# A change to a kernel

A Trainium2 kernel in raw Bass. Each change is traced through the code before it is run; then its result is given, and at the end why.

## The inputs

From the reference program:

~~~python
kernel_name = 'mk_vit_tower_d1_tok_img768_r4_9559c4'
~~~

The reference program's inputs, by name, type and shape:

~~~text
x: float32 [64, 4, 96, 96]
L0_tok_ln1_g: float32 [4096]
L0_tok_ln1_b: float32 [4096]
L0_tok_W_proj: float32 [4096, 192]
L0_tok_b_proj: float32 [192]
L0_tok_ln2_g: float32 [192]
L0_tok_ln2_b: float32 [192]
L0_attn_Wq: float32 [192, 384]
L0_attn_Wk: float32 [192, 384]
L0_attn_Wv: float32 [192, 192]
L0_attn_lambda_p: float32 [12, 1, 1]
L0_attn_Wo: float32 [192, 192]
L0_attn_bo: float32 [192]
L0_ffn_w_fc: float32 [768, 192]
L0_ffn_b_fc: float32 [768]
L0_ffn_w_proj: float32 [192, 768]
L0_ffn_b_proj: float32 [192]
L0_ffn_alpha_e: float32 [3]
L0_ffn_alpha_r: float32 [3]
~~~

## The kernel

This version passes the check below.

~~~python
from contextlib import ExitStack
import concourse.bass as bass
from concourse import mybir
F32 = mybir.dt.float32
F32R = mybir.dt.float32r
ALU = mybir.AluOpType
ACT = mybir.ActivationFunctionType
AX_X = mybir.AxisListType.X
P = 128
PATCH = 32
CH = 4
D1 = CH * PATCH * PATCH
HID = 192
EPS = 1e-5
EMBED = (96, 144, 192)
RATIO = (2, 3, 4)
FF = 768
def vit_block(nc, x, ln1_g, ln1_b, W_proj, b_proj, ln2_g, ln2_b, Wq, Wk, Wv, lambda_p, Wo, bo,
              w_fc, b_fc, w_out, b_out, alpha_e, alpha_r, out):
    B, _, IMG, _ = x.shape
    SIDE = IMG // PATCH
    NTOK = SIDE * SIDE
    BH = 32
    HALVES = B // BH
    TILES = HALVES * SIDE
    TT = SIDE * BH
    HEADS = lambda_p.shape[0]
    DH = HID // HEADS
    HQ = P // BH
    HPG = HEADS // HQ
    GW = HPG * DH
    G5 = 5
    KC = 8
    SLOTS = 4
    NK = D1 // P
    WC = 8
    NC = NK // KC
    NWC = NK // WC
    YW = 2 * HID + 2
    LO = HID + 2
    KH = HID // 2
    SSQ = 400
    MT = FF // P
    HT = SIDE * TT
    SCALE = float(DH) ** -0.5
    XW = TT + 2
    PIECE = SIDE * NTOK * GW
    PIECES = [[(0, 3, 0, 3)], [(3, 3, 0, 6), (0, 3, 3, 3)], [(6, 3, 0, 9), (0, 6, 6, 3)]]
    SCORES = [[(p, m, m == 1) for p in PIECES[i] for m in range(2)] for i in range(SIDE)]
    SCORES += [[(p, m, True) for p in PIECES[0] for m in range(2)],
               [(PIECES[1][0], 0, False), (PIECES[1][0], 1, True), (PIECES[1][1], 0, True), (PIECES[1][1], 1, True)],
               [(PIECES[2][1], 0, False), (PIECES[2][0], 0, True), (PIECES[2][0], 1, True), (PIECES[2][1], 1, True)]]
    GIVEN = [sum(g for _, _, g in tile) for tile in SCORES]
    BEFORE = (sum(GIVEN[:SIDE + 1]), sum(GIVEN) + SIDE - 1)
    EARLY = sum(GIVEN[:SIDE])
    VAR, STD, RSTD, MEAN = 10, 13, 16, 20
    PARTS = [("out", 0), ("out", 1), ("out", 2), ("bias",), ("fc", 0, range(0, 4)), ("fc", 0, range(4, MT)),
             ("fc", 1, range(0, 4)), ("fc", 1, range(4, MT))]
    OUTS = 4
    ctx = ExitStack()
    with ctx:
        def sb(name, shape, dt=F32):
            return ctx.enter_context(nc.sbuf_tensor(name, shape, dt))
        def sem(name):
            return ctx.enter_context(nc.semaphore(name))
        xn = sb("xn", [P, 2, PATCH * IMG])
        xT = sb("xT", [P, SLOTS, KC * TT])
        xh = sb("xh", [P, SLOTS, KC, XW], F32R)
        xl = sb("xl", [P, SLOTS, KC, XW], F32R)
        wraw = sb("wraw", [P, NK, HID])
        whl = sb("whl", [P, NK, YW], F32R)
        squares = sb("squares", [P, PATCH * PATCH])
        oT = squares[:, 0:2 * NTOK * BH].rearrange("p (k n b) -> p k n b", k=2, n=NTOK)
        ssq = sb("ssq", [P, TILES * SIDE])
        rows = sb("rows", [NK, 2, P])
        rows2 = sb("rows2", [NK, 2, P])
        gb = sb("gb", [P, 2, NK])
        ident = sb("ident", [P, P])
        sel = sb("sel", [P, BH])
        ones = sb("ones", [P, TT])
        colsum = sb("colsum", [TT, HID])
        bias1 = sb("bias1", [TT, HID])
        bc = sb("bc", [TT, 5, HID])
        st = sb("st", [TT, 32])
        t1 = sb("t1", [TT, HID])
        t2 = sb("t2", [TT, HID])
        h0 = sb("h0", [TT, TILES, HID])
        hn = sb("hn", [TT, SIDE, HID])
        hT = sb("hT", [KH, 2, TT])
        wqkv = sb("wqkv", [KH, 2, G5 * HID])
        wo = sb("wo", [P, 2, HID])
        qkv = sb("qkv", [TT, HQ * G5 * GW])
        at = [sb(f"at{i}", [P, NTOK, G5 * GW]) for i in range(HALVES)]
        vc = sb("vc", [P, NTOK, GW])
        warm = sb("warm", [P, 2])
        pr = sb("pr", [P, 2, NTOK * NTOK * HPG])
        mx = sb("mx", [P, 2 * NTOK, HPG])
        lam = sb("lam", [P, 2, HPG])
        oc = sb("oc", [P, NTOK, GW])
        hT2 = sb("hT2", [KH, 2, HT])
        w0T = sb("w0T", [KH, 2, FF])
        w1T = sb("w1T", [P, MT, HID])
        brow = sb("brow", [MT, P])
        b0 = sb("b0", [P, MT])
        al = sb("al", [P, 6])
        msk = sb("msk", [P, 3, 3, MT])
        cf = sb("cf", [P, 3, MT])
        cb = sb("cb", [P, 3])
        flat = wraw[:, :, :].rearrange("p a b -> p (a b)")
        prod = flat[:, 0:PIECE]
        pprod = [flat[:, (1 + i) * PIECE:(2 + i) * PIECE] for i in range(2)]
        xTflat = xT[:, :, :].rearrange("p a b -> p (a b)")
        parts = whl[:, :, :].rearrange("p a b -> p (a b)")
        cut = [0]
        def part(rows, blocks, width):
            a = cut[0]
            cut[0] += blocks * width
            return parts[0:rows, a:a + blocks * width].rearrange("p (k f) -> p k f", k=blocks)
        w1p = [part(P, MT, HID) for _ in range(2)]
        gp = [part(P, MT, HT) for _ in range(2)]
        assert cut[0] <= NK * YW
        pprod += [xTflat[:, i * PIECE:(i + 1) * PIECE] for i in range(2)]
        csrow = at[1][TT:TT + 1, 0, 0:HID]
        sc0 = 3 * PIECE
        SW = 2 * NTOK * NTOK * HPG
        sc = [flat[:, sc0 + i * SW:sc0 + (i + 1) * SW].rearrange("p (a s) -> p a s", a=2) for i in range(HALVES)]
        wfc = xn[:, 0, 0:MT * HID].rearrange("p (t e) -> p t e", t=MT)
        wpj = xn[0:KH, 0, MT * HID:MT * HID + 2 * FF].rearrange("p (k h) -> p k h", k=2)
        gT = xn[:, 1, 0:MT * HT].rearrange("p (m t) -> p m t", m=MT)
        ps = ctx.enter_context(nc.psum_tensor("ps", [P, 8, 512], F32))
        Y = [ps[:, 0, :], ps[:, 1, :]]
        QK = [ps[:, 2, :], ps[:, 3, :]]
        TR = ps[:, 4, :]
        WOB = [ps[:, 5, :], ps[:, 7, :], ps[:, 6, :]]
        TRB = [TR[:, 0:HID], ps[:, 0, 0:HID], ps[:, 1, 0:HID]]
        PB, PSM = ps[:, 7, :], ps[:, 6, :]
        PREP = [ps[:, 5, :], ps[:, 6, :], ps[:, 7, :]]
        OTB = [ps[:, 0, :], ps[:, 1, :], ps[:, 4, :]]
        rows_in, w_in = sem("rows_in"), [sem(f"w_in{c}") for c in range(NWC)]
        x_in = [sem(f"x_in{i}") for i in range(2)]
        bc_in, wqkv_in, wo_in, ffn_in = sem("bc_in"), sem("wqkv_in"), sem("wo_in"), sem("ffn_in")
        small_in = sem("small_in")
        at_in = [sem(f"at_in{i}") for i in range(HALVES)]
        out_done = sem("out_done")
        zeroed, ident_ok, sel_ok, ones_ok, msk_ok = (sem("zeroed"), sem("ident_ok"), sem("sel_ok"),
                                                     sem("ones_ok"), sem("msk_ok"))
        rows_ok = sem("rows_ok")
        rowsT_ok, gb_ok, betaW_ok = sem("rowsT_ok"), sem("gb_ok"), sem("betaW_ok")
        wg_ok, wh_ok, wl_ok = sem("wg_ok"), sem("wh_ok"), sem("wl_ok")
        whd_ok, bias_ok = sem("whd_ok"), sem("bias_ok")
        w1h_ok, ffw_ok, gh_ok, gl_ok = sem("w1h_ok"), sem("ffw_ok"), sem("gh_ok"), sem("gl_ok")
        xT_ok, xh_ok, xl_ok, sq_ok = sem("xT_ok"), sem("xh_ok"), sem("xl_ok"), sem("sq_ok")
        chunk_done, y_ok, y_read = sem("chunk_done"), sem("y_ok"), sem("y_read")
        var_ok, std_ok = sem("var_ok"), sem("std_ok")
        hn_ok, tr_ok, hT_ok, qkv_ps_ok, qkv_ok = (sem("hn_ok"), sem("tr_ok"), sem("hT_ok"),
                                                  sem("qkv_ps_ok"), sem("qkv_ok"))
        sc_ok, exp_ok, oc_ok, oT_ps_ok, oT_ok = (sem("sc_ok"), sem("exp_ok"), sem("oc_ok"),
                                                 sem("oT_ps_ok"), sem("oT_ok"))
        wo_ps_ok, h1_ok = sem("wo_ps_ok"), sem("h1_ok")
        hn2_ok, tr2_ok, hT2_ok = sem("hn2_ok"), sem("tr2_ok"), sem("hT2_ok")
        fc_ok, gelu_ok, pj_ok, res_ok = sem("fc_ok"), sem("gelu_ok"), sem("pj_ok"), sem("res_ok")
        prep_ps, prep_sb, wsc_ok, w1_ok, b0_ok = (sem("prep_ps"), sem("prep_sb"), sem("wsc_ok"),
                                                  sem("w1_ok"), sem("b0_ok"))
        lam_ok, cf_ok, fb_ok, bo_ok, fbadd_ok = (sem("lam_ok"), sem("cf_ok"), sem("fb_ok"),
                                                 sem("bo_ok"), sem("fbadd_ok"))
        wlp_ok, x1s_ok, cs_ok, csb_ok, zero_ok = (sem("wlp_ok"), sem("x1s_ok"), sem("cs_ok"), sem("csb_ok"),
                                                  sem("zero_ok"))
        pprod_ok, pprod_used, mix_ok, heads_out = sem("pprod_ok"), sem("pprod_used"), sem("mix_ok"), sem("heads_out")
        dve_step, act_step, pool_step = sem("dve_step"), sem("act_step"), sem("pool_step")
        heads_dram = nc.dram_tensor("heads_dram", (HALVES, HQ, BH, NTOK, G5 * GW), F32, kind="Internal").ap()
        block = ctx.enter_context(nc.Block())
        def load_x(eng, t):
            half, hrow = t // SIDE, t % SIDE
            eng.dma_start(xn[:, t % 2, :],
                          x[half * BH:(half + 1) * BH, :, hrow * PATCH:(hrow + 1) * PATCH, :]
                          .rearrange("b c p v -> c b (p v)")).then_inc(x_in[t % 2], 16)
        def load_w(eng, k):
            wv = W_proj.rearrange("(p q c) n -> c q p n", q=PATCH, c=CH)
            for c in range(CH):
                eng.dma_start(wraw[c * PATCH:(c + 1) * PATCH, k * WC:(k + 1) * WC, :],
                              wv[c, :, k * WC:(k + 1) * WC, :]).then_inc(w_in[k], 16)
        def qk(half, m, n0, nn, m0, mm):
            a, shape = at[half], [P, nn, mm, GW]
            return (a[:, n0:n0 + nn, m * GW:(m + 1) * GW].unsqueeze(2).to_broadcast(shape),
                    a[:, m0:m0 + mm, (2 + m) * GW:(3 + m) * GW].unsqueeze(1).to_broadcast(shape))
        def buffer_of(i):
            return i % 2 if i < EARLY else (i - EARLY + 2) % 4
        def last_of(i):
            return max([j for j in range(i) if buffer_of(j) == buffer_of(i)], default=-1)
        def pv(half, i):
            shape = [P, SIDE, NTOK * HPG, DH]
            return (pr[:, 0, :].rearrange("p (n a) -> p n a", n=NTOK)[:, SIDE * i:SIDE * (i + 1)].unsqueeze(3)
                    .to_broadcast(shape),
                    vc[:, :, :].rearrange("p m (h d) -> p (m h) d", d=DH).unsqueeze(1).to_broadcast(shape))
        @block.sync
        def _(sp):
            sp.dma_start(rows[:, 0, :], ln1_g.rearrange("(p k) -> p k", k=P)).then_inc(rows_in, 16)
            sp.dma_start(rows[:, 1, :], ln1_b.rearrange("(p k) -> p k", k=P)).then_inc(rows_in, 16)
            load_w(sp, 0)
            load_w(sp, 1)
            load_x(sp, 0)
            load_w(sp, 2)
            load_w(sp, 3)
            load_x(sp, 1)
            for i, v in enumerate((b_proj, ln2_g, ln2_b, bo, b_out)):
                sp.dma_start(bc[:, i, :], v.partition_broadcast(TT)).then_inc(bc_in, 16)
            for kt in range(2):
                for w, a, n in ((Wq, 0, 2 * HID), (Wk, 2 * HID, 2 * HID), (Wv, 4 * HID, HID)):
                    sp.dma_start(wqkv[:, kt, a:a + n], w[kt * KH:(kt + 1) * KH, :]).then_inc(wqkv_in, 16)
            sp.wait_ge(zero_ok, 1)
            for g in range(HQ):
                a = 64 * (g % 2)
                sp.dma_start(wo[a:a + GW, g // 2, :], Wo[g * GW:(g + 1) * GW, :]).then_inc(wo_in, 16)
            sp.dma_start(al[:, 0:3], alpha_e.partition_broadcast(P)).then_inc(small_in, 16)
            sp.dma_start(al[:, 3:6], alpha_r.partition_broadcast(P)).then_inc(small_in, 16)
            for g in range(HQ):
                sp.dma_start(lam[g * BH:(g + 1) * BH, 0, :],
                             lambda_p[g * HPG:(g + 1) * HPG, 0, 0].partition_broadcast(BH)).then_inc(small_in, 16)
            sp.dma_start(brow[:, :], b_fc.rearrange("(t p) -> t p", p=P)).then_inc(small_in, 16)
            def send_heads(t):
                half, n0 = t // SIDE, (t % SIDE) * SIDE
                sp.wait_ge(qkv_ok, t + 1)
                for w in range(SIDE):
                    sp.dma_start(heads_dram[half, :, :, n0 + w, :].rearrange("g b e -> b g e"),
                                 qkv[w * BH:(w + 1) * BH, :].rearrange("b (g e) -> b g e", g=HQ))\
                        .then_inc(heads_out, 16)
                sp.wait_ge(heads_out, 16 * SIDE * (t + 1))
                sp.dma_start(at[half][:, n0:n0 + SIDE, :],
                             heads_dram[half, :, :, n0:n0 + SIDE, :].rearrange("g b n e -> (g b) n e"))\
                    .then_inc(at_in[half], 16)
            def slot_free(t):
                sp.wait_ge(xT_ok, NC * (t + 1))
                sp.wait_ge(sq_ok, SIDE * (t + 1))
            for t in range(2, TILES):
                slot_free(t - 2)
                load_x(sp, t)
                if t >= 4:
                    send_heads(t - 4)
            slot_free(TILES - 2)
            sp.dma_start(wfc, w_fc.rearrange("(t p) e -> p t e", p=P)).then_inc(ffn_in, 16)
            sp.dma_start(wpj, w_out.rearrange("(k e) h -> e k h", k=2)).then_inc(ffn_in, 16)
            for t in range(TILES - 4, TILES):
                send_heads(t)
            for t in range(TILES):
                sp.wait_ge(res_ok, t + 1)
                half, hrow = t // SIDE, t % SIDE
                sp.dma_start(out[half * BH:(half + 1) * BH, hrow * SIDE:(hrow + 1) * SIDE, :]
                             .rearrange("b w e -> w b e"),
                             h0[:, t, :]).then_inc(out_done, 16)
            sp.wait_ge(out_done, 16 * TILES)
        @block.gpsimd
        def _(pool):
            pool.memset(ident[:, :], 0.0).then_inc(zeroed, 1)
            pool.wait_ge(zeroed, 1)
            pool.affine_select(out=ident[:, :], in_=ident[:, :], compare_op=ALU.not_equal, fill=1.0, base=0,
                               pattern=[[-1, P]], channel_multiplier=1).then_inc(ident_ok, 1)
            pool.memset(msk[:, :, :, :], 1.0).then_inc(zeroed, 1)
            pool.wait_ge(zeroed, 2)
            for i, e in enumerate(EMBED):
                for j, r in enumerate(RATIO):
                    pool.affine_select(out=msk[:, i, j, :], in_=msk[:, i, j, :], compare_op=ALU.is_gt, fill=0.0,
                                       base=r * e, pattern=[[-P, MT]], channel_multiplier=-1).then_inc(msk_ok, 1)
            def low_x(t, *kcs):
                for kc in kcs or range(NC):
                    pool.wait_ge(xh_ok, NC * t + kc + 1)
                    pool.tensor_tensor(xl[:, kc, :, 0:TT], xT[:, kc, :].rearrange("p (k t) -> p k t", t=TT),
                                       xh[:, kc, :, 0:TT].bitcast(F32), ALU.subtract).then_inc(xl_ok, 1)
            items = [0]
            def item(out, in0, in1):
                i = items[0]
                items[0] += 1
                if last_of(i) >= 0:
                    pool.wait_ge(pprod_used, last_of(i) + 1)
                pool.tensor_tensor(out(pprod[buffer_of(i)]), in0, in1, ALU.mult).then_inc(pprod_ok, 1)
            def scores(t):
                half = t // SIDE
                pool.wait_ge(at_in[half], 16 * (t % SIDE + 1))
                for (n0, nn, m0, mm), m, given in SCORES[t]:
                    if given:
                        item(lambda b: b[:, 0:nn * mm * GW].rearrange("p (n m e) -> p n m e", n=nn, m=mm),
                             *qk(half, m, n0, nn, m0, mm))
            def values(half):
                pool.wait_ge(mix_ok, half + 1)
                for i in range(1, SIDE):
                    item(lambda b: b.rearrange("p (n a d) -> p n a d", n=SIDE, d=DH), *pv(half, i))
            chunk = slice(WC, 2 * WC)
            gw = at[0][:, :, :].rearrange("p n e -> p (n e)")[:, 0:WC * HID].rearrange("p (k e) -> p k e", k=WC)
            pool.wait_ge(gb_ok, 1)
            pool.wait_ge(w_in[1], 16 * CH)
            pool.tensor_tensor(gw, wraw[:, chunk, :], gb[:, 0, chunk].unsqueeze(2).to_broadcast([P, WC, HID]),
                               ALU.mult).then_inc(wg_ok, 1)
            pool.wait_ge(wg_ok, 1)
            pool.wait_ge(wh_ok, 2 * WC)
            pool.tensor_tensor(whl[:, chunk, LO:YW], gw, whl[:, chunk, 0:HID].bitcast(F32),
                               ALU.subtract).then_inc(wlp_ok, 1)
            low_x(0)
            low_x(1)
            n = [0]
            def step(ins):
                n[0] += 1
                ins.then_inc(pool_step, 1)
                pool.wait_ge(pool_step, n[0])
            pool.wait_ge(small_in, 16 * 7)
            pool.wait_ge(msk_ok, 9)
            for j in range(3):
                step(pool.tensor_tensor(msk[:, :, j, :], msk[:, :, j, :],
                                        al[:, 3 + j:4 + j].unsqueeze(2).to_broadcast([P, 3, MT]), ALU.mult))
            step(pool.tensor_tensor(cf[:, :, :], msk[:, :, 0, :], msk[:, :, 1, :], ALU.add))
            step(pool.tensor_tensor(cf[:, :, :], cf[:, :, :], msk[:, :, 2, :], ALU.add))
            step(pool.tensor_tensor(cf[:, :, :], cf[:, :, :], al[:, 0:3].unsqueeze(2).to_broadcast([P, 3, MT]),
                                    ALU.mult))
            step(pool.tensor_tensor(cf[:, 1, :], cf[:, 1, :], cf[:, 2, :], ALU.add))
            step(pool.tensor_tensor(cf[:, 0, :], cf[:, 0, :], cf[:, 1, :], ALU.add))
            step(pool.tensor_tensor(cb[:, 0:1], al[:, 3:4], al[:, 4:5], ALU.add))
            step(pool.tensor_tensor(cb[:, 0:1], cb[:, 0:1], al[:, 5:6], ALU.add))
            step(pool.tensor_tensor(al[:, 0:3], al[:, 0:3], cb[:, 0:1].to_broadcast([P, 3]), ALU.mult))
            step(pool.tensor_tensor(al[:, 1:2], al[:, 1:2], al[:, 2:3], ALU.add))
            step(pool.tensor_tensor(al[:, 0:1], al[:, 0:1], al[:, 1:2], ALU.add))
            pool.wait_ge(bc_in, 16 * 5)
            e0 = 0
            for k, e1 in enumerate(EMBED):
                pool.tensor_tensor(bc[:, 4, e0:e1], bc[:, 4, e0:e1], al[0:TT, k:k + 1].to_broadcast([TT, e1 - e0]),
                                   ALU.mult).then_inc(fb_ok, 1)
                e0 = e1
            for t in range(2, TILES):
                low_x(t, 0, 1)
                if SIDE <= t < TILES - 1:
                    scores(t - SIDE)
                low_x(t, 2, 3)
            scores(SIDE - 1)
            pool.wait_ge(ffn_in, 32)
            e0 = 0
            for k, e1 in enumerate(EMBED):
                v = wfc[:, :, e0:e1]
                pool.tensor_tensor(v, v, cf[:, k, :].unsqueeze(2).to_broadcast([P, MT, e1 - e0]),
                                   ALU.mult).then_inc(wsc_ok, 1)
                e0 = e1
            def residual_bo(t):
                pool.wait_ge(hn_ok, t + 1)
                pool.tensor_tensor(h0[:, t, :], h0[:, t, :], bc[:, 3, :], ALU.add).then_inc(bo_ok, 1)
            def low_hidden(half):
                for m in range(MT - 2):
                    pool.wait_ge(gh_ok, MT * half + m + 1)
                    pool.tensor_tensor(gp[1][:, m, :], gT[:, m, :], gp[0][:, m, :].bitcast(F32),
                                       ALU.subtract).then_inc(gl_ok, 1)
            def residual_fb(t):
                pool.wait_ge(fb_ok, 3)
                pool.wait_ge(hn2_ok, t + 1)
                pool.tensor_tensor(h0[:, t, :], h0[:, t, :], bc[:, 4, :], ALU.add).then_inc(fbadd_ok, 1)
            for t in range(SIDE):
                residual_bo(t)
            pool.wait_ge(prep_sb, 3)
            e0 = 0
            for k, e1 in enumerate(EMBED):
                v = w1T[:, :, e0:e1]
                pool.tensor_tensor(v, v, cf[:, k, :].unsqueeze(2).to_broadcast([P, MT, e1 - e0]),
                                   ALU.mult).then_inc(w1_ok, 1)
                e0 = e1
            pool.wait_ge(xl_ok, NC * TILES)
            scores(3)
            pool.wait_ge(w1h_ok, 1)
            pool.tensor_tensor(w1p[1], w1T[:, :, :], w1p[0].bitcast(F32), ALU.subtract).then_inc(ffw_ok, 1)
            values(0)
            scores(4)
            scores(5)
            for t in range(SIDE, TILES):
                residual_bo(t)
            for t in range(SIDE):
                residual_fb(t)
            low_hidden(0)
            values(1)
            for t in range(SIDE, TILES):
                residual_fb(t)
        @block.scalar
        def _(act):
            lns = [0]
            def sqrt_(tiles=1):
                lns[0] += 1
                act.wait_ge(var_ok, lns[0])
                act.activation(st[:, STD:STD + tiles], st[:, VAR:VAR + tiles], ACT.Sqrt).then_inc(std_ok, 1)
            def split_high(t, kc):
                c = NC * t + kc
                act.wait_ge(xT_ok, c + 1)
                if c >= SLOTS:
                    act.wait_ge(chunk_done, c - SLOTS + 1)
                act.activation(xh[:, kc, :, 0:TT], xT[:, kc, :].rearrange("p (k t) -> p k t", t=TT),
                               ACT.Copy).then_inc(xh_ok, 1)
            def square(t, *ws):
                act.wait_ge(x_in[t % 2], 16 * (t // 2 + 1))
                v = xn[:, t % 2, :].rearrange("p (r w q) -> p w r q", w=SIDE, q=PATCH)
                for w in ws or range(SIDE):
                    if SIDE * t + w:
                        act.wait_ge(sq_ok, SIDE * t + w)
                    act.activation(squares.rearrange("p (r q) -> p r q", q=PATCH), v[:, w], ACT.Square,
                                   accum_out=ssq[:, SIDE * t + w:SIDE * t + w + 1]).then_inc(sq_ok, 1)
            def hT_copy(t):
                act.wait_ge(tr_ok, t + 1)
                act.activation(hT[:, :, :].rearrange("p k t -> p (k t)"), TR[0:KH, 0:2 * TT],
                               ACT.Copy).then_inc(hT_ok, 1)
            def qkv_copy(t):
                act.wait_ge(qkv_ps_ok, t + 1)
                if t:
                    act.wait_ge(heads_out, 16 * SIDE * t)
                w = 2 * G5 * GW
                act.activation(qkv[:, 0:w], QK[0][0:TT, 0:w], ACT.Copy).then_inc(act_step, 1)
                act.activation(qkv[:, w:2 * w], QK[1][0:TT, 0:w], ACT.Copy).then_inc(qkv_ok, 1)
            def high_w(c):
                act.wait_ge(w_in[c], 16 * CH)
                for k in range(c * WC, (c + 1) * WC):
                    act.activation(whl[:, k, 0:HID], wraw[:, k, :], ACT.Copy, scale=gb[:, 0, k:k + 1]).then_inc(wh_ok, 1)
            def table(func):
                act.activation(warm[0:1, 1:2], warm[0:1, 0:1], func).then_inc(act_step, 1)
            def exp_(half):
                act.wait_ge(sc_ok, half + 1)
                act.activation(pr[:, :, :].rearrange("p a b -> p (a b)"), sc[half].rearrange("p a b -> p (a b)"),
                               ACT.Exp, scale=SCALE).then_inc(exp_ok, 1)
            act.wait_ge(zero_ok, 2)
            table(ACT.Sqrt)
            act.wait_ge(gb_ok, 1)
            def ffn_weights(some):
                for i in some:
                    part = PARTS[i]
                    act.wait_ge(prep_ps, i + 1)
                    src = PREP[i % 3]
                    if part[0] == "out":
                        a = 2 * part[1]
                        act.activation(w1T[:, a:a + 2, :].rearrange("p t e -> p (t e)"), src[:, 0:2 * HID],
                                       ACT.Copy).then_inc(prep_sb, 1)
                    elif part[0] == "bias":
                        act.activation(b0[:, :], src[:, 0:MT], ACT.Copy).then_inc(prep_sb, 1)
                    else:
                        a, n = part[2][0] * P, len(part[2]) * P
                        act.activation(w0T[:, part[1], a:a + n], src[0:KH, 0:n], ACT.Copy).then_inc(prep_sb, 1)
            high_w(0)
            high_w(1)
            split_high(0, 0)
            split_high(0, 1)
            high_w(2)
            split_high(0, 2)
            split_high(0, 3)
            square(0)
            for kc in range(NC):
                split_high(1, kc)
            for t in range(TILES):
                ahead = [t + 2] if 0 < t and t + 2 < TILES else [] if t else [1, 2]
                for i in range(SIDE):
                    sqrt_()
                    for a in ahead[0:1]:
                        square(a, i)
                    if t == TILES - 1 and i == 0:
                        ffn_weights(range(OUTS))
                if t:
                    qkv_copy(t - 1)
                if t + 2 < TILES:
                    split_high(t + 2, 0)
                    split_high(t + 2, 1)
                hT_copy(t)
                if t + 2 < TILES:
                    split_high(t + 2, 2)
                    split_high(t + 2, 3)
                for a in ahead[1:]:
                    square(a)
            act.wait_ge(w1_ok, 3)
            act.wait_ge(chunk_done, NC * TILES)
            act.activation(w1p[0], w1T[:, :, :], ACT.Copy).then_inc(w1h_ok, 1)
            act.wait_ge(small_in, 16 * 7)
            act.activation(lam[:, 1, :], lam[:, 0, :], ACT.Exp).then_inc(lam_ok, 1)
            qkv_copy(TILES - 1)
            exp_(0)
            ffn_weights(range(OUTS, len(PARTS)))
            table(ACT.Sqrt)
            def attention_out(half):
                for i in range(SIDE):
                    act.wait_ge(oT_ps_ok, SIDE * half + i + 1)
                    src = OTB[i][0:GW, 0:SIDE * P].rearrange("p (n k g b) -> p g k n b", k=2, g=2, b=BH)
                    for g in range(2):
                        act.activation(oT[64 * g:64 * g + GW, :, SIDE * i:SIDE * (i + 1), :], src[:, g],
                                       ACT.Copy).then_inc(oT_ok, 1)
                sqrt_(SIDE)
                table(ACT.Gelu_apprx_tanh)
                for i in range(SIDE):
                    act.wait_ge(tr2_ok, SIDE * half + i + 1)
                    act.activation(hT2[:, :, i * TT:(i + 1) * TT],
                                   TRB[i][0:KH, :].rearrange("p (k t) -> p k t", k=2),
                                   ACT.Copy).then_inc(hT2_ok, 1)
            def hidden(half, *ms):
                act.wait_ge(b0_ok, 1)
                for m in ms:
                    act.wait_ge(fc_ok, MT * half + m + 1)
                    if half:
                        act.wait_ge(pj_ok, SIDE)
                    act.activation(gT[:, m, :], QK[m % 2][:, 0:HT], ACT.Gelu_apprx_tanh,
                                   bias=b0[:, m:m + 1]).then_inc(gelu_ok, 1)
                    act.wait_ge(gelu_ok, MT * half + m + 1)
                    act.activation(gp[0][:, m, :], gT[:, m, :], ACT.Copy).then_inc(gh_ok, 1)
            attention_out(0)
            hidden(0, 0, 1)
            table(ACT.Exp)
            exp_(1)
            hidden(0, 2, 3, 4, 5)
            table(ACT.Sqrt)
            attention_out(1)
            hidden(1, *range(MT))
        @block.vector
        def _(dve):
            n = [0]
            def step(ins):
                n[0] += 1
                ins.then_inc(dve_step, 1)
                dve.wait_ge(dve_step, n[0])
            lns = [0]
            def rstd(tiles=1):
                lns[0] += 1
                dve.wait_ge(std_ok, lns[0])
                step(dve.reciprocal(st[:, RSTD:RSTD + tiles], st[:, STD:STD + tiles]))
            def turn(t, *kcs):
                dve.wait_ge(x_in[t % 2], 16 * (t // 2 + 1))
                for kc in kcs or range(NC):
                    c = NC * t + kc
                    if c >= SLOTS:
                        dve.wait_ge(xl_ok, c - SLOTS + 1)
                    w = KC * TT
                    dve.transpose(xT[:, kc, :], xn[:, t % 2, kc * w:(kc + 1) * w]).then_inc(xT_ok, 1)
            def variance(src):
                step(dve.bn_stats(st[:, 0:6], src))
                step(dve.bn_aggr(st[:, MEAN:MEAN + 2], st[:, 0:6]))
                dve.tensor_scalar(st[:, VAR:VAR + 1], st[:, MEAN + 1:MEAN + 2], EPS, None, ALU.add).then_inc(var_ok, 1)
            def patch_variance(t):
                y = Y[t % 2]
                dve.wait_ge(y_ok, t + 1)
                if t == 0:
                    step(dve.tensor_copy(csrow, y[TT:TT + 1, 0:HID]))
                    dve.tensor_tensor(csrow, csrow, y[TT:TT + 1, LO:YW], ALU.add).then_inc(cs_ok, 1)
                    dve.wait_ge(csb_ok, 1)
                    step(dve.tensor_copy(colsum[:, :], PSM[0:TT, 0:HID]))
                step(dve.tensor_scalar(st[:, 8:9], y[0:TT, HID:HID + 1], -1.0 / D1, None, ALU.mult))
                step(dve.tensor_scalar(st[:, 9:10], st[:, 8:9], st[:, 8:9], EPS, ALU.mult, ALU.subtract))
                dve.scalar_tensor_tensor(out=st[:, VAR:VAR + 1], in0=y[0:TT, SSQ:SSQ + 1], scalar=1.0 / D1,
                                         in1=st[:, 9:10], op0=ALU.mult, op1=ALU.subtract).then_inc(var_ok, 1)
                step(dve.scalar_tensor_tensor(out=t1[:, :], in0=colsum[:, :], scalar=st[:, 8:9],
                                              in1=y[0:TT, 0:HID], op0=ALU.mult, op1=ALU.add))
                dve.tensor_tensor(t2[:, :], t1[:, :], y[0:TT, LO:YW], ALU.add).then_inc(y_read, 1)
                if t == 0:
                    dve.wait_ge(bc_in, 16 * 5)
                    dve.wait_ge(betaW_ok, NWC)
                    dve.tensor_tensor(bias1[:, :], bc[:, 0, :], PB[0:TT, 0:HID], ALU.add).then_inc(bias_ok, 1)
                    dve.wait_ge(bias_ok, 1)
            def project_rows(t):
                rstd()
                dve.wait_ge(y_read, t + 1)
                step(dve.scalar_tensor_tensor(out=t1[:, :], in0=t2[:, :], scalar=st[:, RSTD:RSTD + 1],
                                              in1=bias1[:, :], op0=ALU.mult, op1=ALU.add))
                variance(t1[:, :])
            def embed_rows(t):
                rstd()
                step(dve.tensor_scalar(t2[:, :], t1[:, :], st[:, MEAN:MEAN + 1], st[:, RSTD:RSTD + 1],
                                       ALU.subtract, ALU.mult))
                step(dve.tensor_tensor(t1[:, :], t2[:, :], bc[:, 1, :], ALU.mult))
                step(dve.tensor_tensor(h0[:, t, :], t1[:, :], bc[:, 2, :], ALU.add))
                variance(h0[:, t, :])
            def norm_rows(t):
                rstd()
                if t >= SIDE:
                    dve.wait_ge(tr_ok, t - SIDE + 1)
                dve.tensor_scalar(hn[:, t % SIDE, :], h0[:, t, :], st[:, MEAN:MEAN + 1], st[:, RSTD:RSTD + 1],
                                  ALU.subtract, ALU.mult).then_inc(hn_ok, 1)
            used = [0]
            def sum_items(out, view):
                used[0] += 1
                dve.wait_ge(pprod_ok, used[0])
                dve.tensor_reduce(out, view(pprod[buffer_of(used[0] - 1)]), AX_X, ALU.add).then_inc(pprod_used, 1)
                dve.wait_ge(pprod_used, used[0])
            def scores(t, some=slice(None)):
                half = t // SIDE
                dve.wait_ge(at_in[half], 16 * (t % SIDE + 1))
                for (n0, nn, m0, mm), m, given in SCORES[t][some]:
                    def view(b):
                        return b[:, 0:nn * mm * GW].rearrange("p (n a d) -> p n a d", n=nn, d=DH)
                    out = sc[half][:, m, :].rearrange("p (n a) -> p n a", n=NTOK)[:, n0:n0 + nn,
                                                                                  m0 * HPG:(m0 + mm) * HPG]
                    if given:
                        sum_items(out, view)
                    else:
                        q, k = qk(half, m, n0, nn, m0, mm)
                        step(dve.tensor_tensor(prod[:, 0:nn * mm * GW].rearrange("p (n m e) -> p n m e", n=nn, m=mm),
                                               q, k, ALU.mult))
                        step(dve.tensor_reduce(out, view(prod), AX_X, ALU.add))
            def by_row(v):
                return v.rearrange("p a (n m h) -> p (a n) m h", n=NTOK, m=NTOK)
            def softmax_max(half):
                s = by_row(sc[half])
                step(dve.tensor_reduce(mx[:, :, :], s.rearrange("p a m h -> p a h m"), AX_X, ALU.max))
                dve.tensor_tensor(s, s, mx[:, :, :].unsqueeze(2).to_broadcast([P, 2 * NTOK, NTOK, HPG]),
                                  ALU.subtract).then_inc(sc_ok, 1)
            def softmax_mix(half):
                e = by_row(pr[:, :, :])
                dve.wait_ge(exp_ok, half + 1)
                step(dve.tensor_reduce(mx[:, :, :], e.rearrange("p a m h -> p a h m"), AX_X, ALU.add))
                step(dve.reciprocal(mx[:, :, :], mx[:, :, :]))
                dve.wait_ge(lam_ok, 1)
                r1 = mx[:, NTOK:2 * NTOK, :]
                step(dve.tensor_tensor(r1, r1, lam[:, 1, :].unsqueeze(1).to_broadcast([P, NTOK, HPG]), ALU.mult))
                step(dve.tensor_tensor(e, e, mx[:, :, :].unsqueeze(2).to_broadcast([P, 2 * NTOK, NTOK, HPG]),
                                       ALU.mult))
                step(dve.tensor_copy(vc[:, :, :], at[half][:, :, 4 * GW:5 * GW]))
                dve.tensor_tensor(pr[:, 0, :], pr[:, 0, :], pr[:, 1, :], ALU.subtract).then_inc(mix_ok, 1)
                dve.wait_ge(mix_ok, half + 1)
            def values(half):
                if half:
                    dve.wait_ge(oT_ps_ok, 3)
                def view(b):
                    return b.rearrange("p (n m e) -> p n e m", n=SIDE, m=NTOK)
                w, v = pv(half, 0)
                step(dve.tensor_tensor(prod.rearrange("p (n a d) -> p n a d", n=SIDE, d=DH), w, v, ALU.mult))
                dve.tensor_reduce(oc[:, 0:SIDE, :], view(prod), AX_X, ALU.add).then_inc(oc_ok, 1)
                dve.wait_ge(oc_ok, half + 1)
                if half:
                    low_hidden(0, MT - 2, MT - 1)
                    for t in range(SIDE):
                        ffn_residual(t)
                for i in range(1, SIDE):
                    sum_items(oc[:, SIDE * i:SIDE * (i + 1), :], view)
            def attn_residual_norm(half):
                for i in range(SIDE):
                    t = SIDE * half + i
                    dve.wait_ge(wo_ps_ok, t + 1)
                    dve.wait_ge(bo_ok, t + 1)
                    dve.tensor_tensor(h0[:, t, :], h0[:, t, :], WOB[i][0:TT, 0:HID], ALU.add).then_inc(h1_ok, 1)
                    dve.wait_ge(h1_ok, t + 1)
                    step(dve.bn_stats(st[:, 0:6], h0[:, t, :]))
                    step(dve.bn_aggr(st[:, MEAN + 2 * i:MEAN + 2 * i + 2], st[:, 0:6]))
                mv = st[:, MEAN:MEAN + 2 * SIDE].rearrange("p (i s) -> p s i", s=2)
                dve.tensor_scalar(st[:, VAR:VAR + SIDE], mv[:, 1, :], EPS, None, ALU.add).then_inc(var_ok, 1)
                rstd(SIDE)
                for i in range(SIDE):
                    t = SIDE * half + i
                    dve.tensor_scalar(hn[:, i, :], h0[:, t, :], mv[:, 0, i:i + 1], st[:, RSTD + i:RSTD + i + 1],
                                      ALU.subtract, ALU.mult).then_inc(hn2_ok, 1)
            def low_hidden(half, *ms):
                for m in ms:
                    dve.wait_ge(gh_ok, MT * half + m + 1)
                    if half == 0:
                        dve.wait_ge(gl_ok, m)
                    dve.tensor_tensor(gp[1][:, m, :], gT[:, m, :], gp[0][:, m, :].bitcast(F32),
                                      ALU.subtract).then_inc(gl_ok, 1)
            def ffn_residual(t):
                dve.wait_ge(pj_ok, t + 1)
                dve.wait_ge(fbadd_ok, t + 1)
                dve.tensor_tensor(h0[:, t, :], h0[:, t, :], WOB[t % SIDE][0:TT, 0:HID], ALU.add).then_inc(res_ok, 1)
            dve.wait_ge(ident_ok, 1)
            dve.tensor_reduce(sel[:, :], ident[:, :].rearrange("p (c b) -> p b c", b=BH), AX_X,
                              ALU.add).then_inc(sel_ok, 1)
            dve.memset(wo[:, :, :], 0.0).then_inc(zero_ok, 1)
            dve.memset(warm[:, :], 1.0).then_inc(zero_ok, 1)
            dve.memset(ones[:, :], 1.0).then_inc(ones_ok, 1)
            dve.memset(whl[:, :, HID:LO].bitcast(F32), 1.0).then_inc(ones_ok, 1)
            dve.memset(xh[:, :, :, TT:XW].bitcast(F32), 1.0).then_inc(ones_ok, 1)
            dve.memset(xl[:, :, :, TT:XW].bitcast(F32), 0.0).then_inc(ones_ok, 1)
            dve.wait_ge(rows_in, 32)
            dve.tensor_copy(rows2[:, :, :].rearrange("p i (c q) -> p i q c", c=CH),
                            rows[:, :, :].rearrange("p i (q c) -> p i q c", c=CH)).then_inc(rows_ok, 1)
            dve.wait_ge(rowsT_ok, 1)
            dve.tensor_copy(gb[:, :, :].rearrange("p a b -> p (a b)"), TR[:, 0:2 * NK]).then_inc(gb_ok, 1)
            dve.wait_ge(gb_ok, 1)
            def low_w(c):
                for k in range(c * WC, (c + 1) * WC):
                    if c < NWC - 1:
                        dve.wait_ge(wh_ok, k + 1)
                    dve.scalar_tensor_tensor(out=whl[:, k, LO:YW], in0=wraw[:, k, :], scalar=gb[:, 0, k:k + 1],
                                             in1=whl[:, k, 0:HID].bitcast(F32), op0=ALU.mult,
                                             op1=ALU.subtract).then_inc(wl_ok, 1)
            def high_w(c):
                for k in range(c * WC, (c + 1) * WC):
                    dve.tensor_scalar(whl[:, k, 0:HID], wraw[:, k, :], gb[:, 0, k:k + 1], None,
                                      ALU.mult).then_inc(whd_ok, 1)
                dve.wait_ge(whd_ok, WC)
            low_w(0)
            turn(0, 0)
            turn(0, 1)
            turn(0, 2)
            low_w(2)
            turn(0, 3)
            dve.wait_ge(w_in[3], 16 * CH)
            high_w(3)
            low_w(3)
            turn(1)
            for t in range(2):
                patch_variance(t)
                project_rows(t)
                embed_rows(t)
                norm_rows(t)
                turn(t + 2)
            patch_variance(2)
            project_rows(2)
            turn(4, 0)
            embed_rows(2)
            turn(4, 1)
            norm_rows(2)
            turn(4, 2, 3)
            scores(0)
            patch_variance(3)
            project_rows(3)
            turn(5, 0)
            embed_rows(3)
            turn(5, 1)
            norm_rows(3)
            turn(5, 2, 3)
            scores(1, slice(0, 2))
            patch_variance(4)
            project_rows(4)
            scores(1, slice(2, 3))
            embed_rows(4)
            scores(1, slice(3, 4))
            norm_rows(4)
            scores(2, slice(0, 1))
            patch_variance(5)
            project_rows(5)
            embed_rows(5)
            norm_rows(5)
            scores(2, slice(1, None))
            softmax_max(0)
            scores(3)
            softmax_mix(0)
            values(0)
            scores(4)
            attn_residual_norm(0)
            dve.wait_ge(prep_sb, 8)
            dve.tensor_tensor(b0[:, :], b0[:, :], cf[:, 0, :], ALU.mult).then_inc(b0_ok, 1)
            scores(5)
            softmax_max(1)
            softmax_mix(1)
            values(1)
            attn_residual_norm(1)
            low_hidden(1, *range(MT))
            for t in range(SIDE, TILES):
                ffn_residual(t)
        @block.tensor
        def _(pe):
            pe.wait_ge(ident_ok, 1)
            pe.wait_ge(rows_ok, 1)
            for i in range(2):
                last = pe.transpose(TR[:, i * NK:(i + 1) * NK], rows2[:, i, :], ident[0:NK, 0:NK])
            last.then_inc(rowsT_ok, 1)
            pe.wait_ge(gb_ok, 1)
            def beta_w(c):
                pe.wait_ge(w_in[c], 16 * CH)
                for k in range(c * WC, (c + 1) * WC):
                    last = pe.matmul(PB[0:TT, 0:HID], gb[:, 1, k:k + 1].to_broadcast([P, TT]), wraw[:, k, :],
                                     start=(k == 0), stop=(k == NK - 1))
                last.then_inc(betaW_ok, 1)
            def project(t, upto):
                y = Y[t % 2]
                for k in range(*upto):
                    c = NC * t + k // KC
                    if k % KC == 0:
                        pe.wait_ge(xl_ok, c + 1)
                    if k == 0 and t >= 2:
                        pe.wait_ge(y_read, t - 1)
                    if t == 0 and k % WC == 0:
                        if k == WC:
                            pe.wait_ge(wlp_ok, 1)
                        else:
                            pe.wait_ge(wl_ok, WC if k == 0 else k)
                    if t == 0 and k == 0:
                        pe.wait_ge(ones_ok, 4)
                    pe.matmul(y[0:TT + 1, 0:YW], xh[:, k // KC, k % KC, 0:TT + 1], whl[:, k, :], start=(k == 0),
                              stop=False)
                    last = pe.matmul(y[0:TT + 1, 0:LO], xl[:, k // KC, k % KC, 0:TT + 1], whl[:, k, 0:LO],
                                     start=False, stop=(k == NK - 1))
                    if k % KC == KC - 1:
                        last.then_inc(chunk_done, 1)
            def sum_squares(t):
                pe.wait_ge(sq_ok, SIDE * (t + 1))
                pe.wait_ge(sel_ok, 1)
                for w in range(SIDE):
                    last = pe.matmul(Y[t % 2][w * BH:(w + 1) * BH, SSQ:SSQ + 1], sel[:, :],
                                     ssq[:, SIDE * t + w:SIDE * t + w + 1], start=True, stop=True)
                last.then_inc(y_ok, 1)
            def turn_rows(t):
                pe.wait_ge(hn_ok, t + 1)
                if t:
                    pe.wait_ge(hT_ok, t)
                for k in range(2):
                    last = pe.transpose(TR[0:KH, k * TT:(k + 1) * TT], hn[:, t % SIDE, k * KH:(k + 1) * KH],
                                        ident[0:TT, 0:TT])
                last.then_inc(tr_ok, 1)
            def heads(t):
                pe.wait_ge(hT_ok, t + 1)
                if t == 0:
                    pe.wait_ge(wqkv_in, 16 * 6)
                else:
                    pe.wait_ge(qkv_ok, t)
                w = wqkv[:, :, :].rearrange("p k (g h e) -> p k h g e", g=G5, h=HQ)
                for b in range(2):
                    for k in range(2):
                        last = pe.matmul(QK[b][0:TT, 0:2 * G5 * GW],
                                         hT[:, k, :], w[:, k, 2 * b:2 * b + 2], start=(k == 0), stop=(k == 1))
                last.then_inc(qkv_ps_ok, 1)
            def ffn_weights(some):
                for i in some:
                    part = PARTS[i]
                    if i >= 3:
                        pe.wait_ge(prep_sb, i - 2)
                    dst = PREP[i % 3]
                    if part[0] == "out":
                        for j in range(2):
                            m = 2 * part[1] + j
                            for k in range(2):
                                a = j * HID + k * KH
                                last = pe.transpose(dst[:, a:a + KH], wpj[:, k, m * P:(m + 1) * P],
                                                    ident[0:KH, 0:KH])
                    elif part[0] == "bias":
                        last = pe.transpose(dst[:, 0:MT], brow[:, :], ident[0:MT, 0:MT])
                    else:
                        pe.wait_ge(wsc_ok, 3)
                        for j, m in enumerate(part[2]):
                            last = pe.transpose(dst[0:KH, j * P:(j + 1) * P],
                                                wfc[:, m, part[1] * KH:(part[1] + 1) * KH], ident[:, :])
                    last.then_inc(prep_ps, 1)
            beta_w(0)
            beta_w(1)
            beta_w(2)
            project(0, (0, NK))
            sum_squares(0)
            pe.wait_ge(cs_ok, 1)
            pe.matmul(PSM[0:TT, 0:HID], ones[TT:TT + 1, :], csrow, start=True, stop=True).then_inc(csb_ok, 1)
            beta_w(3)
            for t in range(1, TILES):
                project(t, (0, 3 * NK // 4))
                if t > 1:
                    turn_rows(t - 1)
                project(t, (3 * NK // 4, NK))
                sum_squares(t)
                if t == 1:
                    turn_rows(0)
                heads(t - 1)
            pe.wait_ge(small_in, 16 * 7)
            pe.wait_ge(ffn_in, 32)
            ffn_weights(range(OUTS))
            turn_rows(TILES - 1)
            heads(TILES - 1)
            ffn_weights(range(OUTS, len(PARTS)))
            def post(half):
                pe.wait_ge(prep_sb, 8)
                def turn_output(i):
                    if i == 0:
                        pe.wait_ge(oc_ok, half + 1)
                    else:
                        pe.wait_ge(pprod_used, BEFORE[half] + i)
                    for j in range(SIDE):
                        last = pe.transpose(OTB[i][0:GW, j * P:(j + 1) * P], oc[:, SIDE * i + j, :], ident[:, :])
                    last.then_inc(oT_ps_ok, 1)
                def output(i):
                    t = SIDE * half + i
                    pe.wait_ge(oT_ok, 2 * (t + 1))
                    if half:
                        pe.wait_ge(res_ok, i + 1)
                    for k in range(2):
                        last = pe.matmul(WOB[i][0:TT, 0:HID],
                                         oT[:, k, SIDE * i:SIDE * (i + 1), :].rearrange("p n b -> p (n b)"),
                                         wo[:, k, :], start=(k == 0), stop=(k == 1))
                    last.then_inc(wo_ps_ok, 1)
                pe.wait_ge(wo_in, 16 * HQ)
                turn_output(0)
                turn_output(1)
                output(0)
                turn_output(2)
                output(1)
                output(2)
                pe.wait_ge(oT_ok, 2 * SIDE * (half + 1))
                if half == 0:
                    pe.wait_ge(hT_ok, TILES)
                for i in range(SIDE):
                    pe.wait_ge(hn2_ok, SIDE * half + i + 1)
                    for k in range(2):
                        last = pe.transpose(TRB[i][0:KH, k * TT:(k + 1) * TT], hn[:, i, k * KH:(k + 1) * KH],
                                            ident[0:TT, 0:TT])
                    last.then_inc(tr2_ok, 1)
                both = ((0, 0), (0, 1), (1, 0))
                pe.wait_ge(hT2_ok, SIDE * (half + 1))
                pe.wait_ge(ffw_ok, 1)
                if half == 0:
                    pe.wait_ge(qkv_ok, TILES)
                def first(m):
                    if MT * half + m >= 2:
                        pe.wait_ge(gelu_ok, MT * half + m - 1)
                    for k in range(2):
                        last = pe.matmul(QK[m % 2][:, 0:HT], w0T[:, k, m * P:(m + 1) * P], hT2[:, k, :],
                                         start=(k == 0), stop=(k == 1))
                    last.then_inc(fc_ok, 1)
                pe.wait_ge(h1_ok, SIDE * (half + 1))
                first(0)
                first(1)
                for m in range(MT):
                    if m + 2 < MT:
                        first(m + 2)
                    pe.wait_ge(gl_ok, MT * half + m + 1)
                    for i in range(SIDE):
                        for a, b in both:
                            last = pe.matmul(WOB[i][0:TT, 0:HID], gp[a][:, m, i * TT:(i + 1) * TT], w1p[b][:, m, :],
                                             start=(m == 0 and a + b == 0), stop=(m == MT - 1 and a == 1))
                        if m == MT - 1:
                            last.then_inc(pj_ok, 1)
            post(0)
            post(1)
_INS = ['x', 'L0_tok_ln1_g', 'L0_tok_ln1_b', 'L0_tok_W_proj', 'L0_tok_b_proj', 'L0_tok_ln2_g', 'L0_tok_ln2_b',
        'L0_attn_Wq', 'L0_attn_Wk', 'L0_attn_Wv', 'L0_attn_lambda_p', 'L0_attn_Wo', 'L0_attn_bo', 'L0_ffn_w_fc',
        'L0_ffn_b_fc', 'L0_ffn_w_proj', 'L0_ffn_b_proj', 'L0_ffn_alpha_e', 'L0_ffn_alpha_r']
_OUTS = [((64, 9, 192), 'float32')]
def kernel(**inputs):
    import numpy as _np
    import concourse.bacc as _bacc
    from concourse import mybir as _mybir
    from concourse.bass_utils import run_bass_kernel_spmd as _run
    nc = _bacc.Bacc("TRN2", target_bir_lowering=False, num_devices=1)
    arrays, args = {}, []
    for name in _INS:
        a = _np.ascontiguousarray(inputs[name])
        arrays[f"in_{name}_dram"] = a
        args.append(nc.dram_tensor(f"in_{name}_dram", a.shape, _mybir.dt.from_np(a.dtype), kind="ExternalInput").ap())
    for i, (shape, dtype) in enumerate(_OUTS):
        dt = _mybir.dt.from_np(_np.dtype(dtype))
        args.append(nc.dram_tensor(f"out_{i}_dram", shape, dt, kind="ExternalOutput").ap())
    vit_block(nc, *args)
    r = _run(nc, [arrays], core_ids=[0])
    got = tuple(r.results[0][f"out_{i}_dram"] for i in range(len(_OUTS)))
    return got[0]
~~~

## The check

Each version is built for the chip and then run in the instruction-level simulator with its race detector on. The run must end, and the outputs must be finite and agree with the reference within bounds. A version can fail by a data race, a semaphore race, a deadlock, NaN or inf, wrong values, a read of memory that it has not written, or a refusal by the build. The simulator fills memory that was never written with NaN and refuses most reads of bytes that still belong to an earlier tile. The race detector takes semaphore waits and drains, with what follows from them, as order. Queue order serves between TensorE's matmuls and transposes, except in the row-tile case below; on another engine it does not order a compute instruction's write after an earlier compute instruction's read, whatever the distance. It also counts as data races, when nothing orders them, two engines on one PSUM bank and 32-partition quadrant, reads included; two matmuls from different row tiles of one tiling mode into one bank and quadrant; and two Pool instructions in which different Q7 cores both read or both write the same 16 partitions, the cores being counted from each operand's start partition. A wait on an engine's compute instruction covers its earlier compute instructions. Most reads of SBUF or PSUM bytes last written under another tensor's name are refused, padding included.

## Change 1, to the kernel above

~~~diff
--- before.py
+++ after.py
@@ -447,7 +447,7 @@
                     sqrt_()
                     for a in ahead[0:1]:
                         square(a, i)
-                    if t == TILES - 1 and i == 0:
+                    if t == TILES - 1 and i == 1:
                         ffn_weights(range(OUTS))
                 if t:
                     qkv_copy(t - 1)
@@ -465,8 +465,8 @@
             act.activation(w1p[0], w1T[:, :, :], ACT.Copy).then_inc(w1h_ok, 1)
             act.wait_ge(small_in, 16 * 7)
             act.activation(lam[:, 1, :], lam[:, 0, :], ACT.Exp).then_inc(lam_ok, 1)
+            exp_(0)
             qkv_copy(TILES - 1)
-            exp_(0)
             ffn_weights(range(OUTS, len(PARTS)))
             table(ACT.Sqrt)
             def attention_out(half):
~~~

### Trace

1. Hunk one: on ScalarE in tile t=5, `ffn_weights(range(OUTS))` moves from after the first `sqrt_()` to after the second. It touches PREP banks 5, 6, 7, 5, `w1T`, `b0`, `prep_ps`, `prep_sb`. Hunk two: `exp_(0)` moves ahead of `qkv_copy(5)`. It touches `sc[0]`, `pr`, `sc_ok`, `exp_ok` against QK banks 2 and 3, `qkv`, `heads_out`, `qkv_ok`.

2. Hunk one, values. The three `sqrt_()` calls of t=5 keep their count: `var_ok` waits 16, 17, 18. `ffn_weights` still handles parts 0 to 3 with `prep_ps` waits 1 to 4. No operand changes.

3. Could the later evacuation block its own producer? PE reaches parts 0 to 3 after `heads(4)`. That needs `hT_ok` 5 and `qkv_ok` 4, both given in ScalarE's t=4 pass (`qkv_copy(3)`, `hT_copy(4)`). `sum_squares(5)` needs `sq_ok` 18, given at t=3, where `ahead` is [5]. Part 3 needs `prep_sb` 1, from part 0 in the same call. `ffn_in` 32 comes after `slot_free(4)`, that is `xT_ok` 24-4=20 and `sq_ok` 15, both earlier. Nothing there waits on `std_ok` 17 or 18.

4. Does DVE wedge between the square roots? The first two roots now come before the prep copies. DVE's `project_rows(5)` takes `std_ok` 16, then gives `var_ok` 17; `embed_rows(5)` takes `std_ok` 17 and gives `var_ok` 18. The third root follows the copies, and the copies wait on PE only. `norm_rows(5)` then gives `hn_ok` 6, which PE's `turn_rows(5)` wants after its four parts. No cycle.

5. Who lost order with hunk one? Waiters on `std_ok` 17 no longer see the prep copies finished. That is DVE, which from `std_ok` 17 on touches neither `w1T` nor banks 5 to 7 before `h0` residuals. Pool waits `prep_sb` 3 itself before scaling `w1T`; DVE waits `prep_sb` 8 before `b0`. PE rewrites bank 6 for part 4 after `prep_sb` 2, bank 7 for part 5 after 3. Closed by those waits.

6. Hunk two: does `sc_ok` 1 need `qkv_copy(5)`? `softmax_max(0)` follows `scores(2, slice(1, None))` and precedes `scores(3)`. It needs `at_in[0]` 48, sent by `send_heads(2)` on `qkv_ok` 3. SP takes tiles 2, 3, 4, 5 in order, so only the last needs `qkv_ok` 6.

7. Pool side: tile 2 uses items 3, 4, 5 on buffers 1, 0, 1. Item 5 waits `pprod_used` 4, which DVE gives on consuming item 3. DVE reaches that after `norm_rows(5)`, already supplied. ScalarE's earlier `w1_ok` 3 wait precedes both reordered calls: Pool gets there through `scores(2)`, `wfc` and `prep_sb` 3, none tied to tile 5 heads.

8. After `exp_(0)`, `qkv_copy(5)` waits `qkv_ps_ok` 6 and `heads_out` 16·3·5=240. `heads(5)` needs `hT_ok` 6 and `qkv_ok` 5, and `send_heads(4)` needs `qkv_ok` 5; all precede. PE meanwhile goes on to part 4 with `prep_sb` 2, and stops at part 7 with `prep_sb` 5 until ScalarE reads part 4 after `qkv_copy(5)`. DVE's `scores(5)` needs tile 5, but comes much later.

9. Does an `exp_ok` waiter miss `qkv_copy(5)`? DVE is the only one and reads `pr`, not `qkv` or banks 2 and 3. PE overwrites QK in `first(0)` behind `pe.wait_ge(qkv_ok, TILES)`. Its `first_mm` clear concerns only those banks. The send DMA waits `qkv_ok` 6, whose copy also covers the earlier half counted on `act_step`; no wait reads `act_step`.

10. Bank 4: `turn_output(2)` overwrites what `hT_copy(5)` read. PE passed `hT_ok` 6 in `heads(5)`. Banks 5 to 7 for WOB are behind `prep_sb` 8.

11. `exp_(0)` operands: `sc[0]` is finished by `sc_ok`; `pr` has no earlier accessor, and DVE reads it after `exp_ok` 1. `lam` is unaffected. The Exp table follows the `lam` Exp, and Copy is a filler in every set according to the Trainium skill's page "ScalarE: Activation LUTs". Function selection is not altered.

12. Weighing: both moves reorder independent ScalarE work. The riskiest change is the QK read by `qkv_copy(5)` now landing after the exponent, near PE's hidden matmuls; `pe.wait_ge(qkv_ok, TILES)` closes it. The deadlock question closes on `send_heads(2)` needing only `qkv_ok` 3. The forecast is a pass.

Verdict before the run: it passes the check (chance of passing: 95 in 100).

### Result

The version passed the check.

## Why change 1 passed

A near version deadlocked:

~~~text
DeadlockException: Deadlock detected!
simulate(): machine quiescent with 16 timeline(s) still parked — deadlock:
  Core 0: PE waits for ACT, ACT waits for PE.
  Core 0: PE is stuck at I-1842 (Matmult, kernel.py:813): prep_sb (Sem162) is 0 and must be >=
~~~

From that version to this one:

~~~diff
--- before.py
+++ after.py
@@ -448,4 +448,6 @@
                     for a in ahead[0:1]:
                         square(a, i)
+                    if t == TILES - 1 and i == 1:
+                        ffn_weights(range(OUTS))
                 if t:
                     qkv_copy(t - 1)
@@ -454,6 +456,4 @@
                     split_high(t + 2, 1)
                 hT_copy(t)
-                if t == TILES - 1:
-                    ffn_weights(range(OUTS))
                 if t + 2 < TILES:
                     split_high(t + 2, 2)
~~~

The tightest place is PE's order at the end of its tile loop. PE runs `ffn_weights(range(OUTS))` before `turn_rows(TILES - 1)`, and part 3 waits `pe.wait_ge(prep_sb, i - 2)`, that is `prep_sb` 1. ScalarE must therefore copy part 0 before it waits on anything that `turn_rows(5)` gives. Its `hT_copy(5)` waits `act.wait_ge(tr_ok, t + 1)`, that is `tr_ok` 6, which comes only from `turn_rows(5)`.

The line `if t == TILES - 1 and i == 1:` keeps the copies inside the square-root loop, ahead of `hT_copy(5)`. The second root needs only `var_ok` 17, which DVE gives at the end of `project_rows(5)`. The last thing that DVE needs from PE for it is `y_ok` 6, which `sum_squares(5)` gives before PE reaches the prep parts.

The near version placed the copies after `hT_copy(t)`. PE stopped with `prep_sb` at 0, which is part 3, its first wait on that semaphore. By program order ScalarE sat on `tr_ok` 6, since PE gives `qkv_ps_ok` 5, the increment that `qkv_copy(4)` wants, before the parts. This matches "PE waits for ACT, ACT waits for PE". The rule comes from the code's own waits and per-engine program order.

Moving `exp_(0)` ahead is safe. `sc_ok` 1 needs tile 2's heads, sent on `qkv_ok` 3, and PE's later QK writes stay behind `pe.wait_ge(qkv_ok, TILES)`.

On a chip. No chip run of this version is shown, and a pass in the simulator leaves that open.

The trace in hindsight. The forecast was right. Steps 3 and 4 decided it: the producer of parts 0 to 3 needs nothing after the second root but `prep_sb` 1, from part 0 in the same call, and `turn_rows(5)` follows those parts. The trace did not name the wait on `tr_ok` 6 in `hT_copy(5)` as the limit of the move.

Step 7 is false in "tile 2 uses items 3, 4, 5 on buffers 1, 0, 1". `SCORES[2]` gives two items, 3 and 4, on buffers 1 and 0, waiting `pprod_used` 2 and 3. "Item 5 waits `pprod_used` 4" is also false: item 5 belongs to tile 3, takes buffer 2 and waits on no `pprod_used`, because `EARLY` is 5. The conclusion stands. The result settles, for the simulator, the doubts about deadlock and about the moved exponent.

To carry over. When evacuation copies move later on one engine, find the first wait on that engine whose increment the producer issues only after its own wait for those copies; the copies must stay ahead of it.
